# A change to a kernel

A Trainium2 kernel in raw Bass. Each change is traced through the code before it is run; then its result is given, and at the end why.

## The inputs

The reference program's inputs, by name, type and shape:

~~~text
x: float32 [12500, 128]
src: int32 [212500]
dst: int32 [212500]
edge_type_8: int32 [212500]
L0_gnn_w1: float32 [8, 128, 128]
L0_gnn_sl1: float32 [128, 128]
L0_gnn_b1: float32 [128]
L0_gnn_w2: float32 [8, 128, 128]
L0_gnn_sl2: float32 [128, 128]
L0_gnn_b2: float32 [128]
L1_gnn_W1: float32 [128, 128]
L1_gnn_b1: float32 [128]
L1_gnn_W2: float32 [128, 128]
L1_gnn_b2: float32 [128]
~~~

## The kernel

This version passes the check below. Parts that the changes do not touch are left out, as marked.

~~~python
import concourse.bass as bass
from concourse import mybir
from contextlib import ExitStack
F32 = mybir.dt.float32
I32 = mybir.dt.int32
BF16 = mybir.dt.bfloat16
ALU = mybir.AluOpType
ACT = mybir.ActivationFunctionType
AX = mybir.AxisListType
P = 128
D = 128
N = 12500
E = 212500
NREL = 8
EPS = 1e-5
KG = 7
GN = 64
# ... lines 18 to 25 stand in the diff
NT = TB * NTB
NG = NT // KG
IT = NG // RING
# ... lines 29 to 36 stand in the diff
LASTN = N - (NCH - 1) * CH
LASTB = -(-LASTN // P)
NB = (NCH - 1) * CB + LASTB
NPAD = NB * P
assert LASTB == 2
ACC = NPAD + GN
# ... lines 43 to 48 stand in the diff
class Chain:
    def __init__(self, eng, sem, base):
        self.eng, self.sem, self.base, self.n = eng, sem, base, 0
    def then(self, ins):
        ins.then_inc(self.sem, 1)
        self.n += 1
        self.eng.wait_ge(self.sem, self.base + self.n)
def gate(eng, passed):
    eng.sem_inc(passed, 1)
def bc_last(ap, n):
    return ap.unsqueeze(len(ap.shape)).broadcast_to([*ap.shape, n])
def build(nc, x, src, dst, rel, w1, sl1, b1, w2, sl2, b2, gw1, gb1, gw2, gb2, out):
    with ExitStack() as top:
        def sb(name, shape, dt=F32):
            return top.enter_context(nc.sbuf_tensor(name, shape, dt))
# ... lines 64 to 68 left out
        c.W = [sb("w1s", [P, NREL, D]), sb("w2s", [P, NREL, D])]
# ... lines 70 to 72 left out
        c.GB = [sb("gb1s", [P, D]), sb("gb2s", [P, D])]
# ... lines 74 to 79 stand in the diff
        c.relf = sb("relf", [P, NT])
        c.lo_b = sb("lo_b", [P, NT])
        c.glo = sb("glo", [P, NG])
        c.key = sb("key", [P, NT])
        c.gs = sb("gs", [P, NG])
        c.off_i = sb("off_i", [1, NG, KG], I32)
        c.gs_i = sb("gs_i", [1, NG], I32)
        c.gs8 = sb("gs8", [1, NG])
        c.step_t, c.step_g, c.carry = sb("step_t", [P, 1]), sb("step_g", [P, 1]), sb("carry", [P, 1])
        c.found = sb("found", [NODES, DEG_COLS + COLS])
# ... lines 90 to 92 left out
        c.acc = sb("acc", [P, ACC])
        c.rounds_i = sb("rounds_i", [1, 2], I32)
        c.ends_i = sb("ends_i", [1, 1 + NCH], I32)
        c.passed = top.enter_context(nc.semaphore("passed"))
        c.psum = [top.enter_context(nc.psum_tensor(f"bank{i}", [P, CH], F32)) for i in range(8)]
        c.iota = c.psum[IOTA_BANK][:, 0:TK]
# ... lines 99 to 107 left out
        c.blocks = None
# ... lines 109 to 116 left out
class Blocks:
# ... lines 118 to 124 stand in the diff
        def sb(name, shape, dt=F32):
            return ctx.enter_context(nc.sbuf_tensor(f"p_{name}", shape, dt))
        def sem(name):
            return ctx.enter_context(nc.semaphore(f"p_{name}"))
# ... lines 129 to 131 left out
        part = [c.acc[0:TB, i * w:(i + 1) * w] for i in range(6)]
# ... lines 133 to 137 left out
        self.pairs = NG // 2
# ... lines 139 to 146 left out
        (self.padded, self.consts, self.ident0, self.weights_in, self.dst_f, self.other_f, self.tiles, self.turned,
         self.placed, self.src_placed, self.tile_out, self.group_in, self.lo_in, self.steps, self.widest_ready,
         self.turned2, self.zeroed, self.ready, self.iota_in, self.iota_out) = (
            sem(n) for n in ("padded", "consts", "ident0", "weights_in", "dst_f", "other_f", "tiles", "turned",
# ... lines 151 to 157 stand in the diff
        before = (NTB - 1) * TB
# ... lines 159 to 167 left out
        for to, of in ((self.tile_lo_d, self.tlo), (self.tile_hi_d, self.thi)):
# ... lines 169 to 172 left out
        for to, of in ((self.glo7, self.tile_lo_d), (self.ghi7, self.tile_hi_d)):
            sync.dma_start(to[:, :, :], of.rearrange("(p g k) -> p g k", g=2, k=KG)).then_inc(self.group_in, 16)
        for to, of in self.loads:
# ... lines 176 to 222 left out
    def act(self, act, first):
# ... lines 224 to 236 left out
        act.wait_ge(self.tiles, 2)
        zero(act, c, c.acc[:, :]).then_inc(self.zeroed, 1)
        act.wait_ge(self.ready, 1)
        act.wait_ge(self.src_placed, self.BANKS)
    def dve(self, dve):
# ... lines 242 to 248 stand in the diff
        dve.tensor_copy(self.rawf[0], self.raw[0]).then_inc(self.dst_f, 1)
        dve.wait_ge(self.dst_f, 1)
        dve.tensor_reduce(self.tlo[:, :], self.rawf[0], AX.X, ALU.min).then_inc(self.tiles, 1)
        dve.tensor_reduce(self.thi[:, :], self.rawf[0], AX.X, ALU.max).then_inc(self.tiles, 1)
        for a, to in ((0, c.node), (2, c.relf)):
# ... lines 254 to 256 left out
        ch = Chain(dve, self.steps, 0)
# ... lines 258 to 269 left out
        dve.wait_ge(self.consts, self.CONSTS)
        ch.then(dve.scalar_tensor_tensor(self.done[:, :], self.ilo[:, :], self.above[:, 0:1], self.count[:, :],
                                         ALU.is_lt, ALU.mult))
        dve.tensor_reduce(self.ends[:, :], self.done[:, :], AX.X, ALU.max).then_inc(self.widest_ready, 1)
# ... lines 274 to 283 stand in the diff
        sp, spi = self.sp, self.spi
        dve.wait_ge(self.turned2, 2)
        dve.tensor_copy(c.ends_i[0:1, 1:1 + NCH], c.psum[7][0:1, 0:NCH]).then_inc(self.consts, 1)
# ... lines 287 to 306 left out
def by_group(a):
    return a[:, :].rearrange("p (g k) -> p g k", k=KG)
# ... lines 309 to 318 left out
def node_blocks(dve, c, ch, gs):
    b = c.blocks
    ch.then(dve.tensor_copy(b.gs_low[:, :], gs[:, :]))
    ch.then(dve.tensor_scalar(b.gs_low[:, :], b.gs_low[:, :], NODES - 1, None, ALU.bitwise_and))
# ... lines 323 to 343 stand in the diff
    ch.then(dve.tensor_tensor(t1[:, :], c.node[:, :], t1[:, :], ALU.is_ge))
# ... lines 345 to 349 left out
    ch.then(dve.tensor_tensor(c.step_t[:, :], c.step_t[:, :], c.carry[:, :], ALU.subtract))
# ... lines 351 to 361 stand in the diff
        self.cols = bass.ds(k * CH, self.n)
        self.blocks = bass.ds(k * CB, b)
# ... lines 364 to 366 left out
def by_chunk(eng, c, q, iteration, early, late):
# ... lines 368 to 384 left out
    late(eng, two, [])
# ... lines 386 to 395 stand in the diff
        assert [s.num - self.landed[0].num for s in self.landed] == list(range(RING))
        self.cleared = sem("cleared")
# ... lines 398 to 427 stand in the diff
            iteration(q, IT, LEFT)
        pool.sem_inc(self.cleared, 1)
        one_round(0)
        if ready is not None:
            pool.wait_ge(ready, 1)
            gate(pool, self.c.passed)
# ... lines 434 to 440 stand in the diff
                pool.sem_clear(landed)
                pool.sem_inc(self.cleared, 1)
                one_round(q)
        pool.end_ifs()
    def wait_rows(self, pe, h, i, tiles):
        pe.wait_ge(self.landed[h], (i * KG + tiles[h]) * 16)
def relational_sum(nc, ctx, c, tag, table, W, tail, prologue):
    def sb(name, shape, dt=F32):
        return ctx.enter_context(nc.sbuf_tensor(f"{tag}_{name}", shape, dt))
# ... lines 450 to 464 stand in the diff
    added = sem("added")
    counted = sem("counted")
    tallied = sem("tallied")
# ... lines 468 to 475 stand in the diff
        if prologue:
# ... lines 477 to 479 left out
    def _(act):
        if prologue:
            prologue.act(act, g.first)
        else:
            g.first(act)
            zero(act, c, c.acc[:, :]).then_inc(zeroed, 1)
        tail.start_act(act)
        rounds = rounds_of(act, c, 0, most)
# ... lines 488 to 502 stand in the diff
    @block.gpsimd
# ... lines 504 to 506 left out
        g.run(pool, prologue and prologue.ready)
# ... lines 508 to 514 stand in the diff
        rounds = rounds_of(pe, c, 0, most)
        with pe.Fori(0, rounds) as q:
            pe.wait_ge(tables, q + 1)
            pe.wait_ge(g.cleared, q + 1)
# ... lines 519 to 556 stand in the diff
        dve.sem_inc(added, 1)
        dve.sem_inc(agg_out, BUFS)
        dve.sem_inc(tallied, 1)
# ... lines 560 to 563 left out
        with dve.If(rounds > 1):
            dve.memset(c.step_t[:, :], 0.0).then_inc(setup, 1)
            dve.memset(c.step_g[:, :], 0.0).then_inc(setup, 1)
# ... lines 567 to 631 stand in the diff
    tag = "r3"
    def sb(name, shape, dt=F32):
        return ctx.enter_context(nc.sbuf_tensor(f"{tag}_{name}", shape, dt))
# ... lines 635 to 643 stand in the diff
    sum_ps = c.psum[0:2]
    block = ctx.enter_context(nc.Block())
# ... lines 646 to 649 left out
    def _(act):
        g.first(act)
        zero(act, c, c.acc[:, :]).then_inc(zeroed, 1)
        rounds = rounds_of(act, c, 1, most)
# ... lines 654 to 661 stand in the diff
    @block.gpsimd
# ... lines 663 to 665 left out
    def _(pe):
        g.start(pe)
        rounds = rounds_of(pe, c, 1, most)
        with pe.Fori(0, rounds) as q:
# ... lines 670 to 684 stand in the diff
    def _(dve):
        dve.sem_inc(added, BUFS)
        tail.start_dve(dve)
# ... lines 688 to 698 stand in the diff
            ch.then(dve.tensor_scalar(c.gs[:, :], c.glo[:, :], c.step_g[:, 0:1], None, ALU.add))
            ch.then(dve.tensor_scalar(c.gs_i[:, :], c.gs[0:1, :], float(NPAD), None, ALU.min))
# ... lines 701 to 736 stand in the diff
            for ch in chunks:
# ... lines 738 to 746 left out
        before = Chunk(q, NCH - 3, q * NCH + (NCH - 3))
        for ch in two:
# ... lines 749 to 757 left out
        mm = pe.transpose(to[:, a * P:(a + 1) * P], of(a), ident[:, :])
    return mm
class Sets:
    def __init__(self, nc, ctx, tag):
        self.nc, self.ctx, self.tag = nc, ctx, tag
# ... lines 763 to 768 left out
    def sb(self, name, shape):
        return self.ctx.enter_context(self.nc.sbuf_tensor(f"{self.tag}_{name}", shape, F32))
    def sem(self, name):
        return self.ctx.enter_context(self.nc.semaphore(f"{self.tag}_{name}"))
    def sems(self, name):
        return [self.sem(f"{name}{s}") for s in range(2)]
class Tail1:
    def __init__(self, nc, ctx, c, x, x1_d):
        new = Sets(nc, ctx, "d1")
        self.c, self.x, self.x1_d = c, x, x1_d
        self.xr, self.yr = new.by_rows("xr"), new.by_rows("yr")
        self.xT = self.pre = self.yT = new.by_cols("xT")
        self.x_in = new.sems("x_in")
        (self.x_turned, self.xT_done, self.selfed, self.pre_done, self.y_act, self.y_turned, self.y_done,
         self.out, self.stored, self.zeroed) = (
            new.sem(n) for n in ("x_turned", "xT_done", "selfed", "pre_done", "y_act", "y_turned", "y_done",
                                 "out", "stored", "zeroed"))
        last = c.psum[7][:, 0:LASTB * P]
        self.PT = self.PS = [c.psum[6], last]
        self.PO = [c.psum[4], last]
    def sync(self, sync, rounds):
# ... lines 790 to 792 left out
        def load(ch):
            sync.wait_ge(self.x_turned, ch.free)
            load_rows(sync, self.xr[ch.s], self.x, ch, self.x_in[ch.s])
        def store(ch):
            sync.wait_ge(self.y_done, ch.m + 2)
            sync.dma_start(rows(self.x1_d, ch), self.yr[ch.s][:, :, :]).then_inc(self.out, 16)
        def settle(ch, chunks=1):
            sync.wait_ge(self.out, ch.m * 16 + 16)
            sync.sem_inc(self.stored, chunks)
# ... lines 802 to 808 stand in the diff
            pe.matmul(self.PS[ch.s][:, :], self.c.SL[0][:, :], self.xT[ch.s][:, :], start=True, stop=True
                      ).then_inc(self.selfed, 1)
    def pe_late(self, pe, chunks, ahead):
        for ch in chunks:
# ... lines 813 to 818 left out
        for ch in chunks:
# ... lines 820 to 822 left out
        for ch in chunks:
# ... lines 824 to 839 left out
        for ch in chunks:
# ... lines 841 to 843 left out
        for ch in chunks:
# ... lines 845 to 849 left out
class Tail2:
    def __init__(self, nc, ctx, c, x, x1_d, z_d, feat_d, h_d):
        new = Sets(nc, ctx, "d2")
        self.c, self.x, self.x1_d, self.z_d, self.feat_d, self.h_d = c, x, x1_d, z_d, feat_d, h_d
        self.x1r, self.xr, self.rr, self.zr, self.fp, self.fr, self.hr = (
            new.by_rows(n) for n in ("x1r", "xr", "rr", "zr", "fp", "fr", "hr"))
        self.xT, self.pre, self.yT, self.zT = (new.by_cols(n) for n in ("xT", "pre", "yT", "zT"))
        self.st, self.mv = new.per_row("st", 6), new.per_row("mv", 2)
        self.sd, self.rstd = new.per_row("sd", 1), new.per_row("rstd", 1)
        self.x1_in, self.x_in = new.sems("x1_in"), new.sems("x_in")
        (self.x_turned, self.xT_done, self.selfed, self.pre_done, self.y_act, self.y_turned,
         self.res_done, self.var_done, self.sd_done, self.z_done, self.z_turned, self.zT_done, self.f_mm, self.f_pre, self.f_done,
         self.h_done, self.out, self.stored, self.steps, self.zeroed) = (
            new.sem(n) for n in ("x_turned", "xT_done", "selfed", "pre_done", "y_act", "y_turned",
                                 "res_done", "var_done", "sd_done", "z_done", "z_turned", "zT_done", "f_mm", "f_pre", "f_done",
                                 "h_done", "out", "stored", "steps", "zeroed"))
        self.spread, self.degs, self.roots, self.dinvs = (new.sem(n) for n in ("spread", "degs", "roots", "dinvs"))
        self.PD = c.psum[7][:, LASTB * P:LASTB * P + NB]
        last = c.psum[7][:, 0:LASTB * P]
        self.PT = self.PS = [c.psum[6], last]
        self.PO = self.PF = [c.psum[4], last]
        self.PZ = [c.psum[5], last]
    def sync(self, sync, rounds):
# ... lines 873 to 876 left out
        def load(ch):
            sync.wait_ge(self.x_turned, ch.free)
            load_rows(sync, self.x1r[ch.s], self.x1_d, ch, self.x1_in[ch.s])
            sync.wait_ge(self.res_done, ch.free)
            load_rows(sync, self.xr[ch.s], self.x, ch, self.x_in[ch.s])
# ... lines 882 to 887 left out
        def store_h(ch):
            sync.wait_ge(self.h_done, ch.m + 1)
            sync.dma_start(rows(self.h_d, ch), self.hr[ch.s][:, :, :]).then_inc(self.out, 16)
        def settle(ch, chunks=1):
            sync.wait_ge(self.out, ch.m * 48 + 48)
            sync.sem_inc(self.stored, chunks)
        prefetched(sync, rounds, load, [store_z, store_feat, store_h], settle)
# ... lines 895 to 901 stand in the diff
# ... lines 902 to 905 left out
        for ch in chunks:
# ... lines 907 to 911 left out
        for ch in chunks:
            pe.wait_ge(self.z_done, ch.m + 1)
            turn(pe, ch, self.PZ[ch.s], lambda a: self.zr[ch.s][:, a, :], c.ident).then_inc(self.z_turned, 1)
        for ch in chunks:
# ... lines 916 to 921 left out
        for ch in chunks:
# ... lines 923 to 925 left out
        for ch in chunks:
# ... lines 927 to 930 left out
        for ch in chunks:
# ... lines 932 to 934 left out
        for ch in chunks:
            act.wait_ge(self.z_turned, ch.m + 1)
            act.copy(self.zT[ch.s][:, :], self.PZ[ch.s][:, :]).then_inc(self.zT_done, 1)
        for ch in chunks:
# ... lines 939 to 962 left out
    def dve_late(self, dve, chunks, ahead):
        c = self.c
        for ch in chunks:
            dve.wait_ge(self.selfed, ch.m + 1)
            dve.tensor_tensor(self.pre[ch.s][:, :], self.PS[ch.s][:, :], c.acc[:, ch.cols], ALU.add
# ... lines 968 to 974 stand in the diff
        for ch in chunks:
            dve.wait_ge(self.res_done, ch.m + 2)
            stats(dve, steps, c.passed, self.rr[ch.s], self.st[ch.s], self.mv[ch.s], ch.b)
            dve.sem_inc(self.var_done, 1)
        for ch in chunks:
# ... lines 980 to 984 left out
        for ch in chunks:
# ... lines 986 to 988 left out
        for ch in chunks:
# ... lines 990 to 996 left out
class Tail3:
    def __init__(self, nc, ctx, c, z_d, feat_d, out):
        new = Sets(nc, ctx, "d3")
        self.c, self.z_d, self.feat_d, self.result = c, z_d, feat_d, out
        self.fr, self.zr, self.ag, self.ur, self.rr, self.r2, self.o = (
            new.by_rows(n) for n in ("fr", "zr", "ag", "ur", "rr", "r2", "o"))
        self.aT, self.uT = new.by_cols("aT"), new.by_cols("uT")
        self.st, self.mv = new.per_row("st", 6), new.per_row("mv", 2)
        self.sd, self.rstd = new.per_row("sd", 1), new.per_row("rstd", 1)
        self.in_ = new.sems("in")
        (self.whole, self.aT_done, self.a_turned, self.u_done, self.u_turned, self.uT_done, self.v_mm,
         self.v_done, self.var_done, self.sd_done, self.o_done, self.out, self.stored, self.steps) = (
            new.sem(n) for n in ("whole", "aT_done", "a_turned", "u_done", "u_turned", "uT_done", "v_mm", "v_done",
                                 "var_done", "sd_done", "o_done", "out", "stored", "steps"))
        last = LASTB * P
        self.PA = self.PV = [c.psum[4], c.psum[6][:, 0:last]]
        self.PU = [c.psum[5], c.psum[7][:, 0:last]]
    def sync(self, sync, rounds):
        sync.sem_inc(self.v_done, 1)
        sync.sem_inc(self.stored, 1)
        def load(ch):
            sync.wait_ge(self.v_done, ch.free)
            load_rows(sync, self.fr[ch.s], self.feat_d, ch, self.in_[ch.s])
            load_rows(sync, self.zr[ch.s], self.z_d, ch, self.in_[ch.s])
        def store(ch):
            sync.wait_ge(self.o_done, ch.m + 1)
            o = self.o[ch.s]
            if ch.last:
                whole = N - LASTN % P
# ... lines 1026 to 1036 stand in the diff
        pass
    def pe_late(self, pe, chunks, ahead):
        c = self.c
        for ch in chunks:
# ... lines 1041 to 1044 left out
        for ch in chunks:
            pe.wait_ge(self.u_done, ch.m + 1)
            turn(pe, ch, self.PU[ch.s], lambda a: self.ur[ch.s][:, a, :], c.ident).then_inc(self.u_turned, 1)
        for ch in chunks:
# ... lines 1049 to 1056 left out
        for ch in chunks:
            act.wait_ge(self.whole, ch.m + 1)
            act.copy(self.aT[ch.s][:, :], self.c.acc[:, ch.cols]).then_inc(self.aT_done, 1)
        for ch in chunks:
            act.wait_ge(self.u_turned, ch.m + 1)
            act.copy(self.uT[ch.s][:, :], self.PU[ch.s][:, :]).then_inc(self.uT_done, 1)
        for ch in chunks:
# ... lines 1064 to 1072 left out
    def dve_late(self, dve, chunks, ahead):
        c = self.c
        dve.sem_inc(self.whole, len(chunks))
        steps = Chain(dve, self.steps, chunks[0].m * 6)
        for ch in chunks:
# ... lines 1078 to 1084 stand in the diff
            dve.wait_ge(self.v_mm, ch.m + 1)
            dve.tensor_tensor(self.rr[ch.s][:, :, :], blocks(self.PV[ch.s][:, :]), self.zr[ch.s][:, :, :], ALU.add
                              ).then_inc(self.v_done, 1)
        for ch in chunks:
# ... lines 1089 to 1093 left out
        for ch in chunks:
# ... lines 1095 to 1104 left out
        ins = dve.bn_stats(st[:, a, :], r[:, a, :])
# ... lines 1106 to 1108 left out
        ins = dve.bn_aggr(mv[:, a, :], st[:, a, :])
# ... lines 1110 to 1112 left out
        ins = dve.tensor_scalar(z[:, a, :], r[:, a, :], mv[:, a, 0:1], rstd[:, a, :], ALU.subtract, ALU.mult)
# ... lines 1114 to 1131 left out
~~~

## The check

Each version is built for the chip and then run in the instruction-level simulator with its race detector on. The run must end, and the outputs must be finite and agree with the reference within bounds. A version can fail by a data race, a semaphore race, a deadlock, NaN or inf, wrong values, a read of memory that it has not written, or a refusal by the build. The simulator fills memory that was never written with NaN and refuses most reads of bytes that still belong to an earlier tile.

## Change 1, to the kernel above

~~~diff
--- before.py
+++ after.py
@@ -18,8 +18,10 @@
 TN = 16
 TK = TN * NREL
 RING = 8
+PAIR = 2
+PR = RING // PAIR
+PT = PAIR * KG
 BUFS = 2
-MIX = 4
 UN = RING * KG
 TB = 119
 NTB = 14
@@ -29,8 +31,9 @@
 TILES = -(-E // P)
 FULL = [KG] * RING
 LEFT = [min(KG, TILES - g * KG) for g in range(IT * RING, NG)]
-assert NT % KG == 0 and min(LEFT) > 0 and RING % BUFS == 0 and NG % BUFS == 0
-assert RING == 2 * MIX and MIX < len(LEFT) < RING
+NGP = NG // PAIR
+assert NT % KG == 0 and min(LEFT) > 0 and NG % PAIR == 0 and RING % PAIR == 0 and PR % BUFS == 0
+assert len(LEFT) % PAIR == 0 and PAIR * BUFS <= len(LEFT) < RING and PAIR == BUFS
 CH = 512
 CB = CH // P
 NCH = -(-N // CH)
@@ -43,6 +46,7 @@
 NODE_BITS = 5
 NODES = 1 << NODE_BITS
 COLS = GN // NODES + 1
+SPOTS = COLS * NODES
 DEG_COLS = NPAD // NODES
 assert P % NODES == 0 and NPAD % NODES == 0
 IOTA_BANK = 3
@@ -74,6 +78,7 @@
         c.ident = sb("ident", [P, P])
         c.zeros_bf = sb("zeros_bf", [P, P], BF16)
         c.zeros = c.zeros_bf[:, 0:1].broadcast_to([P, CH])
+        c.one_bf = sb("one_bf", [P, 1], BF16)
         c.eps = sb("eps", [P, 1])
         c.src_i = sb("src_i", [P, NT + UN], I32)
         c.node = sb("node", [P, NT])
@@ -118,7 +123,7 @@
     def __init__(self, nc, ctx):
         def sb(name, shape, dt=F32):
             return ctx.enter_context(nc.sbuf_tensor(f"b_{name}", shape, dt))
-        self.low, self.block = sb("low", [P, NT]), sb("block", [P, NT])
+        self.spot = sb("spot", [P, NT])
         self.gs_low, self.gs_block, self.gb_i = sb("gs_low", [P, NG], I32), sb("gs_block", [P, NG]), sb("gb_i", [1, NG], I32)
 class Prologue:
     def __init__(self, nc, ctx, c, edges, loads, tile_lo_d, tile_hi_d):
@@ -151,7 +156,7 @@
                              "placed", "src_placed", "tile_out", "group_in", "lo_in", "steps", "widest_ready",
                              "turned2", "zeroed", "ready", "iota_in", "iota_out"))
         self.raw_in = [sem(f"raw_in{n}") for n in range(3)]
-    CONSTS = 10
+    CONSTS = 11
     BANKS = -(-NTB // 4)
     def sync(self, sync):
         full = E // P
@@ -242,7 +247,7 @@
         c = self.c
         for r, pad in zip(self.raw, (N, 0, 0)):
             dve.memset(r[:, NTB - 1, :], pad).then_inc(self.padded, 1)
-        for ap, value in ((c.zeros_bf[:, :], 0.0), (c.eps[:, :], EPS),
+        for ap, value in ((c.zeros_bf[:, :], 0.0), (c.one_bf[:, :], 1.0), (c.eps[:, :], EPS),
                           (c.src_i[:, NT:], 0), (c.ends_i[:, 0:1], 0), (c.step_t[:, :], 0.0), (c.step_g[:, :], 0.0)):
             dve.memset(ap, value).then_inc(self.consts, 1)
         dve.wait_ge(self.raw_in[0], 48)
@@ -274,10 +279,6 @@
         dve.wait_ge(self.placed, 2 * self.BANKS)
         dve.wait_ge(self.iota_in, 1)
         dve.tensor_copy(c.iota, self.iota_sb[:, :]).then_inc(self.iota_out, 1)
-        low_i = c.t[0].bitcast(I32)
-        ch.then(dve.tensor_copy(low_i, c.node[:, :]))
-        ch.then(dve.tensor_scalar(low_i, low_i, NODES - 1, None, ALU.bitwise_and))
-        ch.then(dve.tensor_copy(c.blocks.low[:, :], low_i))
         node_blocks(dve, c, ch, c.glo)
         window_columns(dve, c, ch, c.glo, c.lo_b, c.t[1])
         ch.then(dve.scalar_tensor_tensor(c.key[:, :], c.t[1][:, :], float(NREL), c.relf[:, :], ALU.mult, ALU.add))
@@ -323,21 +324,20 @@
     ch.then(dve.tensor_copy(b.gs_block[:, :], b.gs_low[:, :]))
     ch.then(dve.tensor_tensor(b.gs_block[:, :], gs[:, :], b.gs_block[:, :], ALU.subtract))
     ch.then(dve.tensor_scalar(b.gb_i[:, :], b.gs_block[0:1, :], 1.0 / NODES, float(DEG_COLS), ALU.mult, ALU.min))
-    ch.then(dve.tensor_tensor(b.block[:, :], c.node[:, :], b.low[:, :], ALU.subtract))
-    ch.then(dve.tensor_tensor(by_group(b.block), by_group(b.block), bc_last(b.gs_block[:, :], KG), ALU.subtract))
+    ch.then(dve.tensor_tensor(by_group(b.spot), by_group(c.node), bc_last(b.gs_block[:, :], KG), ALU.subtract))
 def windows(dve, c, ch):
     t1, t2 = c.t
     n = ch.n
     ch.then(dve.tensor_scalar(c.gs[:, :], c.glo[:, :], c.step_g[:, 0:1], None, ALU.add))
     if c.blocks:
-        block = c.blocks.block
+        spot = c.blocks.spot
         node_blocks(dve, c, ch, c.gs)
         ch.then(dve.tensor_tensor(by_group(t1), by_group(c.node), bc_last(c.gs[:, :], KG), ALU.subtract))
         ch.then(dve.tensor_scalar(t2[:, :], t1[:, :], 0.0, None, ALU.is_ge))
         ch.then(dve.scalar_tensor_tensor(t2[:, :], t1[:, :], float(GN), t2[:, :], ALU.is_lt, ALU.mult))
-        ch.then(dve.scalar_tensor_tensor(block[:, :], block[:, :], 1.0, t2[:, :], ALU.add, ALU.mult))
+        ch.then(dve.scalar_tensor_tensor(spot[:, :], spot[:, :], 1.0, t2[:, :], ALU.add, ALU.mult))
         ch.then(dve.tensor_scalar(c.carry[:, :], c.step_t[:, :], FAR, -1.0, ALU.mult, ALU.add))
-        ch.then(dve.tensor_scalar(block[:, :], block[:, :], c.carry[:, 0:1], None, ALU.add))
+        ch.then(dve.tensor_scalar(spot[:, :], spot[:, :], c.carry[:, 0:1], None, ALU.add))
     ch.then(dve.tensor_tensor(by_group(t1), by_group(c.lo_b), bc_last(c.gs[:, :], KG), ALU.max))
     ch.then(dve.tensor_scalar(t1[:, :], t1[:, :], c.step_t[:, 0:1], None, ALU.add))
     window_columns(dve, c, ch, c.gs, t1, t2)
@@ -351,11 +351,11 @@
     ch.then(dve.tensor_tensor(c.step_g[:, :], c.step_g[:, :], c.carry[:, :], ALU.add))
     assert ch.n - n == window_steps(c)
 def window_steps(c):
-    return 29 if c.blocks else 16
+    return 28 if c.blocks else 16
 FAR = 1048576.0
 class Chunk:
     def __init__(self, q, k, m, s=0, b=CB):
-        self.k, self.m, self.s, self.b, self.n = k, m, s, b, b * P
+        self.q, self.k, self.m, self.s, self.b, self.n = q, k, m, s, b, b * P
         self.last = s == 1
         self.i = q if self.last else q * (NCH - 1) + k
         self.free = m + 1 - s
@@ -386,10 +386,10 @@
 def rounds_of(eng, c, which, most):
     return eng.value_load(c.rounds_i[0:1, which:which + 1], min_val=1, max_val=most)
 class Gathers:
-    def __init__(self, nc, ctx, c, tag, table, which, most):
+    def __init__(self, nc, ctx, c, tag, table, which, most, incs):
         def sem(name):
             return ctx.enter_context(nc.semaphore(f"{tag}_{name}"))
-        self.c, self.table, self.which, self.most = c, table, which, most
+        self.c, self.table, self.which, self.most, self.incs = c, table, which, most, incs
         self.rows = ctx.enter_context(nc.sbuf_tensor(f"{tag}_rows", [P, UN, D], F32))
         self.idx = ctx.enter_context(nc.sbuf_tensor(f"{tag}_idx", [P, UN], I32))
         self.landed = [sem(f"landed{h}") for h in range(RING)]
@@ -398,30 +398,32 @@
         self.idx_ready = sem("idx_ready")
         self.summed = sem("summed")
     def start(self, pe):
-        pe.sem_inc(self.summed, RING)
+        pe.sem_inc(self.summed, self.incs * PR)
+    def pairs_summed(self, q, i, p):
+        return q * (self.incs * NGP) + (i * (self.incs * PR) + self.incs * (p + 1))
+    def cols(self, p):
+        return self.idx[:, p * PT:(p + 1) * PT]
     def first(self, act):
-        for h in range(RING):
-            act.copy(self.idx[:, h * KG:(h + 1) * KG], self.c.src_i[:, h * KG:(h + 1) * KG]).then_inc(self.idx_ready, 1)
-    def take(self, act, h, q, i):
-        act.wait_ge(self.idx_ready, (q * (IT + 1) + i - 1) * RING + h + 1)
-        act.wait_ge(self.summed, q * NG + (i * RING + h + 1))
-        act.copy(self.idx[:, h * KG:(h + 1) * KG], self.c.src_i[:, bass.ds(i * UN + h * KG, KG)]
-                 ).then_inc(self.idx_ready, 1)
+        for p in range(PR):
+            act.copy(self.cols(p), self.c.src_i[:, p * PT:(p + 1) * PT]).then_inc(self.idx_ready, 1)
+    def take(self, act, p, q, i):
+        act.wait_ge(self.idx_ready, (q * (IT + 1) + i - 1) * PR + p + 1)
+        act.wait_ge(self.summed, self.pairs_summed(q, i, p))
+        act.copy(self.cols(p), self.c.src_i[:, bass.ds(i * UN + p * PT, PT)]).then_inc(self.idx_ready, 1)
     def again(self, act, q):
-        act.wait_ge(self.summed, q * NG + (NG + RING))
-        for h in range(RING):
-            self.take(act, h, q + 1, 0)
+        for p in range(PR):
+            self.take(act, p, q + 1, 0)
     def run(self, pool, ready):
         def iteration(q, i, tiles):
-            for h in range(len(tiles)):
-                pool.wait_ge(self.idx_ready, (q * (IT + 1) + i) * RING + h + 1)
-                pool.wait_ge(self.summed, q * NG + (i * RING + h + 1))
+            for p in range(len(tiles) // PAIR):
+                pool.wait_ge(self.idx_ready, (q * (IT + 1) + i) * PR + p + 1)
                 gate(pool, self.c.passed)
-                for s in range(h * KG, h * KG + tiles[h]):
-                    pool.indirect_dma_start(
-                        out=self.rows[:, s, :], out_offset=None, in_=self.table[:, :],
-                        in_offset=bass.IndirectOffsetOnAxis(ap=self.idx[:, s:s + 1], axis=0)
-                    ).then_inc(self.landed[h], 16)
+                for h in range(p * PAIR, (p + 1) * PAIR):
+                    for s in range(h * KG, h * KG + tiles[h]):
+                        pool.indirect_dma_start(
+                            out=self.rows[:, s, :], out_offset=None, in_=self.table[:, :],
+                            in_offset=bass.IndirectOffsetOnAxis(ap=self.idx[:, s:s + 1], axis=0)
+                        ).then_inc(self.landed[h], 16)
         def one_round(q):
             with pool.Fori(0, IT) as i:
                 iteration(q, i, FULL)
@@ -434,7 +436,7 @@
         rounds = rounds_of(pool, self.c, self.which, self.most)
         with pool.If(rounds > 1):
             with pool.Fori(1, rounds) as q:
-                pool.wait_ge(self.summed, q * NG + RING)
+                pool.wait_ge(self.summed, q * (self.incs * NGP) + self.incs * PR)
                 gate(pool, self.c.passed)
                 landed = range(self.landed[0].num, self.landed[0].num + RING)
                 pool.dma_reset(landed)
@@ -450,15 +452,15 @@
     def sem(name):
         return ctx.enter_context(nc.semaphore(f"{tag}_{name}"))
     most = 4 * (N // GN + 1) + 1
-    g = Gathers(nc, ctx, c, tag, table, 0, most)
+    g = Gathers(nc, ctx, c, tag, table, 0, most, PAIR)
     summed = g.summed
-    S = sb("S", [P, BUFS, KG, TK])
+    S = sb("S", [P, BUFS, PT, TK])
     agg = sb("agg", [P, RING, GN, NREL])
     c.t = [S[:, :, :, :].rearrange("p b k n -> p (b k n)")[:, 0:NT],
            agg[:, :, :, :].rearrange("p h n r -> p (h n r)")[:, 0:NT]]
     counts = prologue is not None
-    hot_low = sb("hot_low", [P, BUFS, KG, NODES], BF16) if counts else None
-    hot_block = sb("hot_block", [P, BUFS, KG, COLS], BF16) if counts else None
+    hot = sb("hot", [P, BUFS, PT, SPOTS], BF16) if counts else None
+    part = sb("part", [P, BUFS, PAIR, SPOTS], BF16) if counts else None
     hot_ready = sem("hot_ready")
     agg_out = sem("agg_out")
     mixed = sem("mixed")
@@ -468,8 +470,8 @@
     tables = sem("tables")
     steps, table_steps, setup = sem("steps"), sem("table_steps"), sem("setup")
     zeroed, zeros = (prologue.zeroed, 2) if prologue else (sem("zeroed"), 1)
-    agg_ps, mix_ps, cnt_ps = c.psum[0:2], c.psum[2], c.psum[5][0:NODES, 0:COLS]
-    NIT = 2 * IT + 2
+    agg_ps, mix_ps, cnt_ps = c.psum[0:2], c.psum[2], c.psum[5][0:NODES, 0:PAIR * COLS]
+    NIT = IT + 1
     block = ctx.enter_context(nc.Block())
     @block.sync
     def _(sync):
@@ -488,15 +490,14 @@
         with act.Fori(0, rounds) as q:
             def iteration(i, tiles):
                 n = act.snap(q * NG + i * RING)
-                it = act.snap(q * NIT + i * 2)
+                act.wait_ge(mixed, q * NIT + i + 1)
+                gate(act, c.passed)
                 for h in range(len(tiles)):
                     act.wait_ge(summed, n + (h + 1 + RING))
-                    if h % MIX == 0:
-                        act.wait_ge(mixed, it + (1 + h // MIX))
                     act.copy(agg[:, h, :, :], agg_ps[h % BUFS][:, :].rearrange("p (n r) -> p n r", r=NREL)
                              ).then_inc(agg_out, 1)
-                    if tiles is FULL:
-                        g.take(act, h, q, i + 1)
+                    if tiles is FULL and h % PAIR == PAIR - 1:
+                        g.take(act, h // PAIR, q, i + 1)
             by_chunk(act, c, q, iteration, tail.act_early, tail.act_late)
             g.again(act, q)
         tail.end_act(act, rounds)
@@ -508,7 +509,7 @@
     @block.tensor
     def _(pe):
         g.start(pe)
-        pe.sem_inc(mixed, 2)
+        pe.sem_inc(mixed, 1)
         tail.start_pe(pe)
         if prologue:
             prologue.pe(pe)
@@ -519,38 +520,41 @@
             gate(pe, c.passed)
             def iteration(i, tiles):
                 n = pe.snap(q * NG + i * RING)
-                it = pe.snap(q * NIT + i * 2)
-                def mix(half, groups):
-                    pe.wait_ge(agg_out, n + (half * MIX + groups + BUFS))
-                    pe.wait_ge(added, it + (half + 1))
-                    for r in range(NREL):
-                        mm = pe.matmul(mix_ps[:, 0:groups * GN], W[:, r, :],
-                                       agg[:, half * MIX:half * MIX + groups, :, r],
-                                       start=(r == 0), stop=(r == NREL - 1))
-                    mm.then_inc(mixed, 1)
-                for h in range(len(tiles)):
-                    b = h % BUFS
+                np = pe.snap(q * NGP + i * PR)
+                for p in range(len(tiles) // PAIR):
+                    pb = p % BUFS
                     _, offs = nc.values_load_multi_w_load_instructions(
-                        c.off_i[0:1, bass.ds(i * RING + h, 1), :], engines=bass.OrderedEngineSet([pe.engine]),
+                        c.off_i[0:1, bass.ds(i * RING + p * PAIR, PAIR), :], engines=bass.OrderedEngineSet([pe.engine]),
                         min_val=0, max_val=(GN - TN) * NREL, skip_runtime_bounds_check_because="clamped on the chip")
-                    pe.wait_ge(agg_out, n + (h + 1))
-                    pe.matmul(agg_ps[b][:, :], c.zeros_bf[:, :], c.zeros, start=True, stop=False,
-                              skip_group_check=True)
-                    pe.wait_ge(hot_ready, n + (h + 1))
-                    if counts:
-                        pe.wait_ge(tallied, n + (h + 1))
+                    for j in range(PAIR):
+                        h = p * PAIR + j
+                        pe.wait_ge(agg_out, n + (h + 1))
+                        pe.matmul(agg_ps[j][:, :], c.zeros_bf[:, :], c.zeros, start=True, stop=False,
+                                  skip_group_check=True)
+                        if j == 0:
+                            pe.wait_ge(hot_ready, np + (p + 1))
+                            if counts:
+                                pe.wait_ge(tallied, np + (p + 1))
+                                for of in range(PAIR):
+                                    for b in range(COLS):
+                                        at = of * COLS + b
+                                        mm = pe.matmul(cnt_ps[:, at:at + 1],
+                                                       part[:, pb, of, b * NODES:(b + 1) * NODES], c.one_bf[:, :],
+                                                       start=True, stop=True)
+                                mm.then_inc(counted, 1)
+                        g.wait_rows(pe, h, i, tiles)
                         for k in range(tiles[h]):
-                            mm = pe.matmul(cnt_ps, hot_low[:, b, k, :], hot_block[:, b, k, :],
-                                           start=(k == 0), stop=(k == tiles[h] - 1))
-                        mm.then_inc(counted, 1)
-                    g.wait_rows(pe, h, i, tiles)
-                    for k in range(tiles[h]):
-                        mm = pe.matmul(agg_ps[b][:, bass.ds(offs[k], TK)], g.rows[:, h * KG + k, :], S[:, b, k, :],
-                                       start=False, stop=(k == tiles[h] - 1), skip_group_check=True)
-                    mm.then_inc(summed, 1)
-                    if h == MIX:
-                        mix(0, MIX)
-                mix(1, len(tiles) - MIX)
+                            mm = pe.matmul(agg_ps[j][:, bass.ds(offs[j * KG + k], TK)], g.rows[:, h * KG + k, :],
+                                           S[:, pb, j * KG + k, :], start=False, stop=(k == tiles[h] - 1),
+                                           skip_group_check=True)
+                        mm.then_inc(summed, 1)
+                groups = len(tiles)
+                pe.wait_ge(agg_out, n + (groups + BUFS))
+                pe.wait_ge(added, q * NIT + i + 1)
+                for r in range(NREL):
+                    mm = pe.matmul(mix_ps[:, 0:groups * GN], W[:, r, :], agg[:, 0:groups, :, r],
+                                   start=(r == 0), stop=(r == NREL - 1))
+                mm.then_inc(mixed, 1)
             by_chunk(pe, c, q, iteration, tail.pe_early, tail.pe_late)
     @block.vector
     def _(dve):
@@ -567,65 +571,67 @@
             dve.wait_ge(setup, 2)
             gate(dve, c.passed)
         dve.end_ifs()
-        def one_hot(h, q, i):
-            b = h % BUFS
-            dve.wait_ge(summed, q * NG + (i * RING + (h + 1 - BUFS + RING)))
+        def one_hot(p, q, i, ch):
+            b = p % BUFS
+            at = bass.ds(i * UN + p * PT, PT)
+            dve.wait_ge(summed, g.pairs_summed(q, i, p - BUFS + PR))
             if counts:
-                dve.tensor_tensor(
-                    hot_low[:, b, :, :], c.iota[:, 0:NODES].unsqueeze(1).broadcast_to([P, KG, NODES]),
-                    bc_last(c.blocks.low[:, bass.ds(i * UN + h * KG, KG)], NODES), ALU.is_equal)
-                dve.tensor_tensor(
-                    hot_block[:, b, :, :], c.iota[:, 0:COLS * NODES:NODES].unsqueeze(1).broadcast_to([P, KG, COLS]),
-                    bc_last(c.blocks.block[:, bass.ds(i * UN + h * KG, KG)], COLS), ALU.is_equal)
-            dve.tensor_tensor(
-                S[:, b, :, :], c.iota[:, :].unsqueeze(1).broadcast_to([P, KG, TK]),
-                bc_last(c.key[:, bass.ds(i * UN + h * KG, KG)], TK), ALU.is_equal).then_inc(hot_ready, 1)
-        per_group = 2 if counts else 1
+                ch.then(dve.tensor_tensor(hot[:, b, :, :], spots.unsqueeze(1).broadcast_to([P, PT, SPOTS]),
+                                          bc_last(c.blocks.spot[:, at], SPOTS), ALU.is_equal))
+                with nc.allow_low_precision("counts of at most KG"):
+                    dve.tensor_reduce(part[:, b, :, :], hot[:, b, :, :].rearrange("p (j k) n -> p j n k", k=KG), AX.X,
+                                      ALU.add)
+            dve.tensor_tensor(S[:, b, :, :], c.iota[:, :].unsqueeze(1).broadcast_to([P, PT, TK]),
+                              bc_last(c.key[:, at], TK), ALU.is_equal).then_inc(hot_ready, 1)
+        spots = c.iota[:, 0:SPOTS]
+        first_steps = BUFS if counts else 0
+        def pass_steps(tiles):
+            pairs = len(tiles) // PAIR
+            ahead = pairs if tiles is FULL else max(pairs - BUFS, 0)
+            return (pairs + ahead if counts else 0) + len(tiles) - 1
+        round_steps = first_steps + IT * pass_steps(FULL) + pass_steps(LEFT)
         with dve.Fori(0, rounds) as q:
             with dve.If(rounds > 1):
                 windows(dve, c, Chain(dve, table_steps, q * window_steps(c)))
                 gate(dve, c.passed)
             dve.end_ifs()
             dve.sem_inc(tables, 1)
-            for h in range(BUFS):
-                one_hot(h, q, 0)
+            ch = Chain(dve, steps, q * round_steps)
+            for p in range(BUFS):
+                one_hot(p, q, 0, ch)
             dve.wait_ge(zeroed, zeros)
             gate(dve, c.passed)
             def iteration(i, tiles):
                 n = dve.snap(q * NG + i * RING)
-                it = dve.snap(q * NIT + i * 2)
-                ch = Chain(dve, steps, n * per_group)
-                def load(table, half, groups, most):
+                np = dve.snap(q * NGP + i * PR)
+                pairs = len(tiles) // PAIR
+                ch = Chain(dve, steps, q * round_steps + (i * pass_steps(FULL) + first_steps))
+                def load(table, most):
                     _, values = nc.values_load_multi_w_load_instructions(
-                        table[0:1, bass.ds(i * RING + half * MIX, groups)],
-                        engines=bass.OrderedEngineSet([dve.engine]), min_val=0, max_val=most,
-                        skip_runtime_bounds_check_because="clamped on the chip")
+                        table[0:1, bass.ds(i * RING, len(tiles))], engines=bass.OrderedEngineSet([dve.engine]),
+                        min_val=0, max_val=most, skip_runtime_bounds_check_because="clamped on the chip")
                     return values
-                def add(half, starts):
-                    dve.wait_ge(mixed, it + (half + 3))
-                    for j, start in enumerate(starts):
-                        window = c.acc[:, bass.ds(start, GN)]
-                        ch.then(dve.tensor_tensor(window, window, mix_ps[:, j * GN:(j + 1) * GN], ALU.add))
-                    dve.sem_inc(added, 1)
-                for h in range(len(tiles)):
-                    if h % MIX == 0:
-                        groups = min(MIX, len(tiles) - h)
-                        if h:
-                            ahead = starts
-                        starts = load(c.gs_i, h // MIX, groups, NPAD)
-                        if counts:
-                            blocks_at = load(c.blocks.gb_i, h // MIX, groups, DEG_COLS)
+                blocks_at = load(c.blocks.gb_i, DEG_COLS) if counts else None
+                for p in range(pairs):
                     if counts:
-                        dve.wait_ge(counted, n + (h + 1))
-                        window = c.found[:, bass.ds(blocks_at[h % MIX], COLS)]
-                        ch.then(dve.tensor_tensor(window, window, cnt_ps, ALU.add))
-                        dve.sem_inc(tallied, 1)
-                    if tiles is FULL or h + BUFS < len(tiles):
-                        one_hot((h + BUFS) % RING, q, i + (h + BUFS) // RING)
-                    if h == MIX:
-                        add(0, ahead)
-                add(1, starts)
-                assert ch.n == per_group * len(tiles)
+                        dve.wait_ge(counted, np + (p + 1))
+                        for j in range(PAIR):
+                            window = c.found[:, bass.ds(blocks_at[p * PAIR + j], COLS)]
+                            ins = dve.tensor_tensor(window, window, cnt_ps[:, j * COLS:(j + 1) * COLS], ALU.add)
+                            if j < PAIR - 1:
+                                ch.then(ins)
+                        ins.then_inc(tallied, 1)
+                    if tiles is FULL or p + BUFS < pairs:
+                        one_hot((p + BUFS) % PR, q, i + (p + BUFS) // PR, ch)
+                starts = load(c.gs_i, NPAD)
+                dve.wait_ge(mixed, q * NIT + i + 2)
+                for j, start in enumerate(starts):
+                    window = c.acc[:, bass.ds(start, GN)]
+                    ins = dve.tensor_tensor(window, window, mix_ps[:, j * GN:(j + 1) * GN], ALU.add)
+                    if j < len(starts) - 1:
+                        ch.then(ins)
+                ins.then_inc(added, 1)
+                assert ch.n == pass_steps(tiles)
             by_chunk(dve, c, q, iteration, tail.dve_early, tail.dve_late)
         tail.end_dve(dve)
 def plain_sum(nc, ctx, c, table, tail):
@@ -635,9 +641,9 @@
     def sem(name):
         return ctx.enter_context(nc.semaphore(f"{tag}_{name}"))
     most = N // GN + 2
-    g = Gathers(nc, ctx, c, tag, table, 1, most)
+    g = Gathers(nc, ctx, c, tag, table, 1, most, 1)
     summed = g.summed
-    S = sb("S", [P, BUFS, KG, GN])
+    S = sb("S", [P, BUFS, PT, GN])
     hot_ready = sem("hot_ready")
     added = sem("added")
     steps, table_steps, setup, zeroed = sem("steps"), sem("table_steps"), sem("setup"), sem("zeroed")
@@ -654,8 +660,8 @@
         with act.Fori(0, rounds) as q:
             def iteration(i, tiles):
                 if tiles is FULL:
-                    for h in range(RING):
-                        g.take(act, h, q, i + 1)
+                    for p in range(PR):
+                        g.take(act, p, q, i + 1)
             by_chunk(act, c, q, iteration, tail.act_early, tail.act_late)
             g.again(act, q)
         tail.end_act(act, rounds)
@@ -670,15 +676,17 @@
             pe.wait_ge(g.cleared, q + 1)
             gate(pe, c.passed)
             def iteration(i, tiles):
-                n = pe.snap(q * NG + i * RING)
-                for h in range(len(tiles)):
-                    b = h % BUFS
-                    pe.wait_ge(added, n + (h + 1))
-                    pe.wait_ge(hot_ready, n + (h + 1))
-                    g.wait_rows(pe, h, i, tiles)
-                    for k in range(tiles[h]):
-                        mm = pe.matmul(sum_ps[b][:, 0:GN], g.rows[:, h * KG + k, :], S[:, b, k, :], start=(k == 0),
-                                       stop=(k == tiles[h] - 1))
+                np = pe.snap(q * NGP + i * PR)
+                for p in range(len(tiles) // PAIR):
+                    b = p % BUFS
+                    pe.wait_ge(added, np + (p + 1))
+                    pe.wait_ge(hot_ready, np + (p + 1))
+                    for j in range(PAIR):
+                        h = p * PAIR + j
+                        g.wait_rows(pe, h, i, tiles)
+                        for k in range(tiles[h]):
+                            mm = pe.matmul(sum_ps[b][:, j * GN:(j + 1) * GN], g.rows[:, h * KG + k, :],
+                                           S[:, b, j * KG + k, :], start=(k == 0), stop=(k == tiles[h] - 1))
                     mm.then_inc(summed, 1)
             by_chunk(pe, c, q, iteration, tail.pe_early, tail.pe_late)
     @block.vector
@@ -688,11 +696,11 @@
         dve.memset(c.step_g[:, :], 0.0).then_inc(setup, 1)
         dve.wait_ge(setup, 1)
         rounds = rounds_of(dve, c, 1, most)
-        def one_hot(h, q, i):
-            dve.wait_ge(summed, q * NG + (i * RING + (h + 1 - BUFS + RING)))
+        def one_hot(p, q, i):
+            dve.wait_ge(summed, g.pairs_summed(q, i, p - BUFS + PR))
             dve.tensor_tensor(
-                S[:, h % BUFS, :, :], c.iota[:, 0:GN].unsqueeze(1).broadcast_to([P, KG, GN]),
-                bc_last(c.key[:, bass.ds(i * UN + h * KG, KG)], GN), ALU.is_equal).then_inc(hot_ready, 1)
+                S[:, p % BUFS, :, :], c.iota[:, 0:GN].unsqueeze(1).broadcast_to([P, PT, GN]),
+                bc_last(c.key[:, bass.ds(i * UN + p * PT, PT)], GN), ALU.is_equal).then_inc(hot_ready, 1)
         per_table = 4
         with dve.Fori(0, rounds) as q:
             ch = Chain(dve, table_steps, q * per_table)
@@ -701,36 +709,42 @@
             ch.then(dve.tensor_tensor(by_group(c.key), by_group(c.node), bc_last(c.gs[:, :], KG), ALU.subtract))
             ch.then(dve.tensor_scalar(c.step_g[:, :], c.step_g[:, :], float(GN), None, ALU.add))
             assert ch.n == per_table
-            for h in range(BUFS):
-                one_hot(h, q, 0)
+            for p in range(BUFS):
+                one_hot(p, q, 0)
             dve.wait_ge(zeroed, 1)
             gate(dve, c.passed)
             def iteration(i, tiles):
-                n = dve.snap(q * NG + i * RING)
-                ch = Chain(dve, steps, n)
+                np = dve.snap(q * NGP + i * PR)
+                ch = Chain(dve, steps, np * (PAIR - 1))
                 _, starts = nc.values_load_multi_w_load_instructions(
                     c.gs_i[0:1, bass.ds(i * RING, len(tiles))], engines=bass.OrderedEngineSet([dve.engine]),
                     min_val=0, max_val=NPAD, skip_runtime_bounds_check_because="clamped on the chip")
-                for h in range(len(tiles)):
-                    dve.wait_ge(summed, n + (h + 1 + RING))
-                    window = c.acc[:, bass.ds(starts[h], GN)]
-                    ch.then(dve.tensor_tensor(window, window, sum_ps[h % BUFS][:, 0:GN], ALU.add))
-                    dve.sem_inc(added, 1)
-                    if tiles is FULL or h + BUFS < len(tiles):
-                        one_hot((h + BUFS) % RING, q, i + (h + BUFS) // RING)
+                for p in range(len(tiles) // PAIR):
+                    dve.wait_ge(summed, np + (p + 1 + PR))
+                    for j in range(PAIR):
+                        window = c.acc[:, bass.ds(starts[p * PAIR + j], GN)]
+                        ins = dve.tensor_tensor(window, window, sum_ps[p % BUFS][:, j * GN:(j + 1) * GN], ALU.add)
+                        if j < PAIR - 1:
+                            ch.then(ins)
+                    ins.then_inc(added, 1)
+                    if tiles is FULL or p + BUFS < len(tiles) // PAIR:
+                        one_hot((p + BUFS) % PR, q, i + (p + BUFS) // PR)
             by_chunk(dve, c, q, iteration, tail.dve_early, tail.dve_late)
         tail.end_dve(dve)
 def rows(table, ch):
     return table[ch.cols, :].rearrange("(a p) f -> p a f", p=P)
 def load_rows(eng, to, table, ch, landed):
-    if ch.last and table.shape[0] == N:
+    if not ch.last:
+        eng.dma_start(to[:, :, :], rows(table, ch)).then_inc(landed, 16)
+    elif table.shape[0] == N:
         part = LASTN % P
         eng.dma_start(to[:, 0, :], table[N - LASTN:N - part, :]).then_inc(landed, 16)
         eng.dma_start(to[0:part, 1, :], table[N - part:N, :]).then_inc(landed, 16)
     else:
-        h = ch.b // 2
-        for a in (0, h):
-            eng.dma_start(to[:, a:a + h, :], rows(table, ch)[:, a:a + h, :]).then_inc(landed, 16)
+        for a in range(LASTB):
+            eng.dma_start(to[:, a, :], rows(table, ch)[:, a, :]).then_inc(landed, 16)
+def rows_in(ch, tables=1):
+    return (ch.i + 1) * ((LASTB if ch.last else 1) * 16 * tables)
 def prefetched(sync, rounds, load, stores, settle):
     def store(*chunks):
         for one in stores:
@@ -802,7 +816,7 @@
         prefetched(sync, rounds, load, [store], settle)
     def pe_early(self, pe, chunks):
         for ch in chunks:
-            pe.wait_ge(self.x_in[ch.s], ch.i * 32 + 32)
+            pe.wait_ge(self.x_in[ch.s], rows_in(ch))
             turn(pe, ch, self.PT[ch.s], lambda a: self.xr[ch.s][:, a, :], self.c.ident).then_inc(self.x_turned, 1)
         for ch in chunks:
             pe.wait_ge(self.xT_done, ch.m + 1)
@@ -895,7 +909,7 @@
     def pe_early(self, pe, chunks):
         c = self.c
         for ch in chunks:
-            pe.wait_ge(self.x1_in[ch.s], ch.i * 32 + 32)
+            pe.wait_ge(self.x1_in[ch.s], rows_in(ch))
             turn(pe, ch, self.PT[ch.s], lambda a: self.x1r[ch.s][:, a, :], c.ident).then_inc(self.x_turned, 1)
         for ch in chunks:
             pe.wait_ge(self.xT_done, ch.m + 1)
@@ -968,7 +982,7 @@
                               ).then_inc(self.pre_done, 1)
         for ch in chunks:
             dve.wait_ge(self.y_turned, ch.m + 1)
-            dve.wait_ge(self.x_in[ch.s], ch.i * 32 + 32)
+            dve.wait_ge(self.x_in[ch.s], rows_in(ch))
             dve.tensor_tensor(self.rr[ch.s][:, :, :], blocks(self.PO[ch.s][:, :]), self.xr[ch.s][:, :, :], ALU.add
                               ).then_inc(self.res_done, 1)
         steps = Chain(dve, self.steps, chunks[0].m * 4)
@@ -1026,11 +1040,9 @@
                 sync.dma_start(self.result[N - LASTN:whole, :], o[:, 0, :]).then_inc(self.out, 16)
                 sync.dma_start(self.result[whole:N, :], o[0:N - whole, 1, :]).then_inc(self.out, 16)
             else:
-                for a in (0, CB // 2):
-                    sync.dma_start(rows(self.result, ch)[:, a:a + CB // 2, :], o[:, a:a + CB // 2, :]
-                                   ).then_inc(self.out, 16)
+                sync.dma_start(rows(self.result, ch), o[:, :, :]).then_inc(self.out, 16)
         def settle(ch, chunks=1):
-            sync.wait_ge(self.out, ch.m * 32 + 32)
+            sync.wait_ge(self.out, ch.m * 16 + (ch.q * 16 + (32 if ch.last else 16)))
             sync.sem_inc(self.stored, chunks)
         prefetched(sync, rounds, load, [store], settle)
     def pe_early(self, pe, chunks):
@@ -1078,7 +1090,7 @@
             dve.wait_ge(self.a_turned, ch.m + 1)
             steps.then(dve.tensor_tensor(self.ag[ch.s][:, :, :], blocks(self.PA[ch.s][:, :]),
                                          bc_last(c.dinv[:, ch.blocks], D), ALU.mult))
-            dve.wait_ge(self.in_[ch.s], ch.i * 64 + 64)
+            dve.wait_ge(self.in_[ch.s], rows_in(ch, 2))
             dve.tensor_tensor(self.ur[ch.s][:, :, :], self.fr[ch.s][:, :, :], self.ag[ch.s][:, :, :], ALU.subtract
                               ).then_inc(self.u_done, 1)
         for ch in chunks:
~~~

### Trace

1. Hunks in order.
   - Constants: `PAIR=2`, `PR=4`, `PT=14`, `NGP`, `SPOTS=96`; `MIX` goes.
   - `one_bf`, with `CONSTS` 10→11.
   - `low`/`block` become `spot`; `window_steps` 29→28; `Chunk` gains `q`.
   - `Gathers`: `idx` and `summed` are handled per pair, with `incs`; Pool's wait on `summed` in `iteration` goes.
   - `relational_sum`: `S`, `hot`, `part`, six columns in `cnt_ps` (bank 5), one mix per pass, last adds carry `tallied`/`added`.
   - `plain_sum`: two groups per bank in `sum_ps`, last add of a pair carries `added`.
   - Row loads: one DMA per non-last chunk, `rows_in`; Tail3 store and `settle`.

2. Constants. NT = 119·14 = 1666, NG = 238, IT = 29, TILES = 1661, `LEFT` = [7,7,7,7,7,2]. NGP = 119, three pairs in `LEFT`. The asserts hold: 6 % 2 = 0 and 4 ≤ 6 < 8. `COLS` = 3, so `SPOTS` = 96 ≤ TK = 128. `one_bf` adds one memset, matching 11, before the `consts` wait.

3. Are the `spot` values equivalent? `spot` = node − block base, and a one-hot of 96 against `c.iota[:, 0:SPOTS]` replaces the low and block hots. Column b of the count is `part[:, pb, of, b*32:(b+1)*32]` against ones, giving [32,1], the old (low, block) entry. The mask `(spot+1)*t2` then `+carry` matches the old `block` handling. One add less in `node_blocks` gives 28. Closed.

4. Is `part` ordered? `ch.then` on `hot` waits before `tensor_reduce` reads it; the reduction of seven ones is exact in bf16 and stands under `allow_low_precision`. `hot_ready` rides on the later `S` write on the same in-order Vector queue. Slot reuse waits `pairs_summed(q, i, p - BUFS + PR)`: for p=2, i=0 that is 2·(2−2+4+1) = 10, initial 8 plus two groups, so pair 0 is summed. Each count matmul has `start=True, stop=True` on its own column; clearing bits leaves data, as the Trainium skill's PSUM page states. Closed.

5. Chain counts in r1. `FULL`: 4 tally + 4 hot + 7 adds = 15 = 4+4+8−1. `LEFT`: 3+1+5 = 9. The two opening hots are `first_steps`. Closed.

6. r1 semaphores. `mixed` starts at 1; ACT waits `q*30+i+1`, DVE `+2`. `added` starts at 1; PE waits `q*30+i+1`. So pass i+1's mix, and hence its adds, come after pass i's last add. `tallied` likewise: PE's counts for pair p+1 wait for pair p's last tally, so `found` adds are ordered across pairs. PE pair 0 needs only opening hots, and one_hot(p+2) needs pair p: no cycle.

7. Gathers without Pool's `summed` wait in `iteration`: `take` waits `summed` before raising `idx_ready`, so row reuse is ordered through ACT. In r3 `again` for p=0, q=0 waits 119+1 = 120, i.e. 116 pairs done, while `LEFT` pair 116 uses the same `idx`. Is that a hole? The last `act_late` waits `whole`, which DVE raises after waiting on `summed` for all 119 pairs. In r1 ACT has itself waited on every group in `LEFT`. Closed on the printed lines, given that `late` comes last in `by_chunk`, as its line `late(eng, two, [])` indicates.

8. Loads and stores. Set 0: one increment of 16 per chunk, `(i+1)*16`. Set 1: two, `(q+1)*32`; Tail3 doubles both. `settle` in round q: 25 chunks give 25·16+16, matching `m*16 + q*16 + (32 or 16)`. Closed.

9. r3's accumulation. The lines are `ins = dve.tensor_tensor(window, window, sum_ps[...], ALU.add)`, `if j < PAIR - 1: ch.then(ins)`, then `ins.then_inc(added, 1)`. Only j=0 is waited for by DVE. Before, every add went through `ch.then`. Is the j=1 add of pair p complete before the j=0 add of pair p+1 reads `c.acc`?
   - Pair p+1's add waits `summed >= np+(p+1)+1+PR`, so PE must finish pair p+1.
   - PE pair p+1 waits `added >= np+(p+1)+1`. `dve.sem_inc(added, BUFS)` starts it at 2, so this needs np+p pairs added: pairs up to p−1 only.
   - Numbers, q=0, i=0: pair 1 needs `added >= 2`, true at the start. `summed` for pair 1 can therefore be reached with pair 0's last add in flight.
   - `hot_ready` for pair 1 comes from the opening one-hots, before any add. `one_hot(2)` between the adds waits `summed` for pair 0, which precedes pair 0's add. Neither supplies the order.

10. Do the two windows share columns? A group holds 7·128 = 896 edges; 212500/12500 = 17 edges per node gives about 53 nodes per group, if destinations come about in order as these windows assume. A window is `GN` = 64 wide, so neighbouring groups' windows overlap by roughly 11 columns. The second add reads and rewrites columns that the first writes.

11. Does Vector queue order close it? The Trainium skill's VectorE page says that DRAIN does not make a same-engine read-after-write safe; a semaphore or one intervening Vector operation removes the stale read on silicon. In `FULL` a one-hot stands between. In `LEFT`, `p + BUFS < 3` holds only for p=0, so between pairs 1 and 2 no Vector operation stands: the j=1 add of groups' pair 117 is followed directly by pair 118's j=0 add. No completion wait orders them either way.

12. The end of a pass has the same hole. Tail3 runs `dve.sem_inc(self.whole, len(chunks))`, and ACT then does `act.copy(self.aT..., self.c.acc[:, ch.cols])`. The last pair's j=1 add (group 237, ending near node 12499, in chunk 24's columns 12288 to 12543) is not waited for by DVE. The PSUM page says that a standalone sequencer increment is not a completion signal. In r1 the last add of a pass likewise meets the read `c.acc[:, ch.cols]` in `dve_late` after a wait on `selfed`, whose matmul shows no wait on that add. The body of `by_chunk` is left out, but it receives no `added`.

13. Space: `S` in r1 grows 7168 bytes, `hot` and `part` 6144, against 6664 saved on `low`/`block` and 980 on the old hots; the total cannot be formed. The new operands are legal: at most one PSUM input per Vector instruction and PE counts into one bank.

14. Weighing: counts, addressing, gathers and DMA thresholds close. What remains is the dropped wait on the last add: r1's and Tail3's read of `c.acc` at the end of a pass, and r3's pair-to-pair overlap, which the printed lines show wholly unordered. Values may come out right in a simulation that finishes Vector work in order, but the race detector looks for a completion order. The forecast is a data race on `c.acc`.

Verdict before the run: it fails with a data race (chance of passing: 21 in 100).

### Result

The version failed with a data race.

~~~text
RaceCondition: Single-core race (core 0)
READ(acc) without proper synchronization with prior op WRITE(acc) which is DVE instruction #390, but this READ is only synchronized with DVE instructions through #389.
Prior Instruction I-4266 : DVE TensorTensor out=[dt.float32@acc_set:R[DVE_tmp_4269][[12608, 128], [1, 64]]] in=[dt.float32@acc_set:R[DVE_tmp_4269][[12608, 128], [1, 64]], dt.float32@bank2_set+448:[[512, 128], [1, 64]]] op=AluOpType.add  update:S[r1_added]++1
Current Instruction I-4282 : DVE TensorTensor out=[dt.float32@d1_xT0_set:[[512, 128], [1, 512]]] in=[dt.float32@bank6_set:[[512, 128], [1, 512]], dt.float32@acc_set:R[DVE_tmp_4287][[12608, 128], [1, 512]]] op=AluOpType.add  update:S[d1_pre_done]++1
~~~

## Trying a fix

Step 12 found it. DVE #390, I-4266, is the j=7 add (`bank2_set+448`, `update:S[r1_added]++1`); the reader I-4282 in `dve_late` is covered only through #389. DVE must wait for its own closing `added`, likewise in r3 (step 9) and for `tallied`.

~~~diff
--- before.py
+++ after.py
@@ -622,4 +622,5 @@
                                 ch.then(ins)
                         ins.then_inc(tallied, 1)
+                        dve.wait_ge(tallied, np + (p + 2))
                     if tiles is FULL or p + BUFS < pairs:
                         one_hot((p + BUFS) % PR, q, i + (p + BUFS) // PR, ch)
@@ -632,4 +633,5 @@
                         ch.then(ins)
                 ins.then_inc(added, 1)
+                dve.wait_ge(added, q * NIT + i + 2)
                 assert ch.n == pass_steps(tiles)
             by_chunk(dve, c, q, iteration, tail.dve_early, tail.dve_late)
@@ -728,4 +730,5 @@
                             ch.then(ins)
                     ins.then_inc(added, 1)
+                    dve.wait_ge(added, np + (p + 1 + BUFS))
                     if tiles is FULL or p + BUFS < len(tiles) // PAIR:
                         one_hot((p + BUFS) % PR, q, i + (p + BUFS) // PR)
~~~

In r1 `added` and `tallied` start at 1, so the closing counts are `q * NIT + i + 2` and `np + p + 2`; in r3 `added` starts at `BUFS`, giving `np + p + 1 + BUFS`. Each wait follows its own increment, so no cycle arises, and no memory or chain step is added. Later reads of `c.acc` and `c.found` become ordered. The remaining risk is a fault that this early stop hid in the later stages, such as the `settle` counts. Chance of passing: 84 in 100.

The patched version passed the check.

The pass confirms that the r1 wait cures the reported race. The waits in r3 and on `tallied` were not tested alone, and the patched version was not run on a chip. "for `tallied`" is not shown to be a must: between pairs `pe.wait_ge(tallied, np + (p + 1))` already orders the tallies, so the new wait is not needed there. It also orders the last tally before later Vector instructions, but the lines that read `c.found` afterwards are left out. The waits on `tallied` and in r3 hold the following one-hots until the add is complete; the wait on `added` in r1 stands after the one-hots of its pass. The pairing stays.

## Why change 1 failed

The deciding rule comes from the message: the read must be synchronized with the prior write. Before the change every add of a pass went through `ch.then`, so the Vector engine waited for its own last add. PE waits on `added` only before a mix, so `selfed` does not carry that completion.

Chip harm is unclear: the Trainium skill's VectorE page says that one intervening Vector operation removes the stale read, and `dve_early` is not printed.

The trace in hindsight. The forecast was right. Step 12 decided it: "In r1 the last add of a pass likewise meets the read", which is the reported pair; step 14 lists it first. Its worked example is Tail3's chunk 24, whereas the reported case is a `FULL` pass with a 512-column chunk.

Step 3 has a slip: its "One add less" is one subtract less; 29−1=28 holds.

Steps 7 and 12 rest on the left-out `by_chunk`, and step 10 on an assumed edge order. The race of steps 9 to 11 in r3 was not reported by a run: the failing run stopped in r1, and the patched version has the wait. The patched version leaves the gathers, `rows_in` and the chain counts unchanged, so those doubts are settled in the simulator for the paths that this run took.

To carry over. When a chained instruction's increment is moved to another semaphore, check that its completion is still ordered before a later read or write of the same bytes, for example by a wait or an explicit drain on its own engine or by a chain of waits through another, as `tallied` has between pairs. Waiting for all but the last leaves that last write open unless something else, such as that chain or an explicit drain, covers it.
